# A change to a kernel

A Trainium2 kernel in raw Bass. Each change is traced through the code before it is run; then its result is given, and at the end why.

## The inputs

From the reference program:

~~~python
kernel_name = 'mk_decoder_preln_d2_seqx_r8_a91ad9'
~~~

The reference program's inputs, by name, type and shape:

~~~text
x: float32 [4, 256, 256]
itok_BxS_13_99985: int32 [4, 256]
ctx_2048: float32 [4, 256, 256]
L0_attn_Wq: float32 [256, 256]
L0_attn_bq: float32 [256]
L0_attn_Wk: float32 [64, 256]
L0_attn_bk: float32 [64]
L0_attn_Wv: float32 [64, 256]
L0_attn_bv: float32 [64]
L0_attn_Wo: float32 [256, 256]
L0_attn_bo: float32 [256]
L0_ffn_gate_w: float32 [8, 256]
L0_ffn_w1: float32 [8, 256, 352]
L0_ffn_w2: float32 [8, 176, 256]
L0_ffn_sw1: float32 [176, 256]
L0_ffn_sw2: float32 [176, 256]
L0_ffn_sw3: float32 [256, 176]
L1_attn_in_proj_w: float32 [2112, 256]
L1_attn_conv1d_weight: float32 [1536, 1, 4]
L1_attn_conv1d_bias: float32 [1536]
L1_attn_z_bias: float32 [512]
L1_attn_D: float32 [64]
L1_attn_out_proj_w: float32 [256, 512]
L1_ffn_gate_weight: float32 [8, 256]
L1_ffn_gate_up_weights: float32 [8, 352, 256]
L1_ffn_down_weights: float32 [8, 256, 176]
L1_ffn_shared_gate_up: float32 [704, 256]
L1_ffn_shared_down: float32 [256, 352]
~~~

## The kernel

This version passes the check below. Parts that the changes do not touch are left out, as marked.

~~~python
from contextlib import ExitStack
import numpy as np
import concourse.bass as bass
from concourse import mybir
ALU = mybir.AluOpType
ACT = mybir.ActivationFunctionType
AX = mybir.AxisListType
F32 = mybir.dt.float32
F32R = mybir.dt.float32r
BF16 = mybir.dt.bfloat16
I32 = mybir.dt.int32
U32 = mybir.dt.uint32
P = 128
B, L, D = 4, 256, 256
TOK = B * L
NT = L // P
KD = D // P
# ... lines 18 to 37 left out
DI, NS, NG, NV = 512, 64, 8, 64
PV = DI // NV
CONV = DI + 2 * NG * NS
CT = CONV // P
KS = 4
NB = 12
HG = 4
NHG = NV // HG
PAIRS = CT // 2
BESIDE_C = 8
FIRST_PAIRS = 9
FIRST_SPLITS = (8, 11)
# ... lines 50 to 59 stand in the diff
def schedule(stages):
    steps = []
    after = {s: stages[i + 1] if i + 1 < len(stages) else None for i, s in enumerate(stages)}
# ... lines 63 to 70 left out
        turn(stages[0], b)
    late, last_norm = [], []
    beside_c = BESIDE_C if "D" in stages and stages[stages.index("D") - 1:stages.index("D")] == "C" else 0
# ... lines 74 to 80 stand in the diff
        steps.append(("th", "D", divmod(m, PAIRS)))
        steps.append(("silu", "D", divmod(m, PAIRS)))
    for s in stages:
        steps.append(("switch", s, 0))
        nxt = after[s]
# ... lines 86 to 152 left out
        elif s in "CF":
            for hf in range(2):
# ... lines 155 to 182 left out
                for b in (2 * hf, 2 * hf + 1):
                    norm(s, b)
                    late.append((nxt, b))
        elif s == "D":
            if not beside_c:
                steps.append(("d_init", s, 0))
# ... lines 189 to 239 stand in the diff
                        norm(s, b - 1)
                    if b > 1:
                        turn(nxt, b - 2)
            turn(nxt, B - 2)
# ... lines 244 to 250 stand in the diff
        if kind in ("lt", "m_t", "gate", "cw_t", "dt_in", "at", "dy_t"):
            fill("T", kind, s, i)
        if kind == "dz":
            fill("V", kind, s, i)
        if kind == "acum":
# ... lines 256 to 278 left out
        if kind == "moe" and i[1] < SHARED[s] + ROUTED:
            fill("G", kind, s, *i)
            if i[1] >= SHARED[s]:
                fill("W", kind, s, *i)
        if kind == "b_y":
            fill("Y", s, i)
        if kind == "moe_y":
# ... lines 286 to 301 stand in the diff
            fill("T", kind, s, i)
        if kind == "state" and i % 2 == 1:
            for par in range(2):
                fill("V", kind, s, i, par)
        if kind == "dy":
            fill("V", kind, s, i)
    return at
def decoder(nc, A, out, stages="ABCDEF"):
    steps = schedule(stages)
    at = number(steps)
    with ExitStack() as ctx:
# ... lines 313 to 315 left out
            return ctx.enter_context(nc.psum_tensor(name, [P, 512], F32))
        def sem(name):
            return ctx.enter_context(nc.semaphore(name))
# ... lines 319 to 324 stand in the diff
        CW = bank[4]
        Y = bank[5:7]
        x = sb("x", [P, B * NT, D])
# ... lines 328 to 334 left out
        ident = sb("ident", [P, P])
# ... lines 336 to 361 left out
        win = sb("win", [P, KD, CONV + DI + NV])
        wout = sb("wout", [P, DI // P, D])
# ... lines 364 to 373 left out
        sb("before", [P, BEFORE])
# ... lines 375 to 411 left out
        xs = cut(2 * CT * L).rearrange("p (c i t) -> p c i t", c=2, i=CT)
        zt = cut(DI)
        zs = cut(2 * DI).rearrange("p (c n) -> p c n", c=2)
        NU = B * NT
        ddt = cut(NU * NV)
# ... lines 417 to 427 left out
        Xt = cut(2 * DI).rearrange("p (c n) -> p c n", c=2)
        Bt = cut(DI)
# ... lines 430 to 432 left out
        NM = 8
        M4 = cut(4 * 512).rearrange("p (c n) -> p c n", c=4)
        M = [M4[:, c, :] if c < 4 else early[:, (c - 4) * 512:(c - 3) * 512] for c in range(NM)]
        stt = cut(NG // 2 * NS).rearrange("p (g n) -> p g n", g=NG // 2)
        yo = cut(DI)
        yf = cut(DI)
        yfT = ys.rearrange("p (k q) -> p k q", k=DI // P)
        t_a, t_abs, t_u, t_1u = M[0:4]
        t_max, t_rest = yf, yo
        def sems(names):
            return [sem(n) for n in names.split()]
        x_in, const_in, attn_in, ctx_in, tok_in, gate_in, mix_in, hot_in = sems(
            "x_in const_in attn_in ctx_in tok_in gate_in mix_in hot_in")
        w_in = [sem(f"w_in{i}") for i in range(NW)]
        wh_ready, wl_ready, ah_ready, al_ready, x_split = sems("wh_ready wl_ready ah_ready al_ready x_split")
        w_used, stored, init = sems("w_used stored init")
# ... lines 449 to 454 stand in the diff
            "qk_ready v_copied parts_ready q_stacked stack_ready")
        mp_ready, m_landed, pv_used, attn_added = sems(
            "mp_ready m_landed pv_used attn_added")
        mask_ready, xm_dve, xm_pool, hm_dve, hm_pool, s_ready = sems("mask_ready xm_dve xm_pool hm_dve hm_pool s_ready")
        gsub_ready, gexp_ready, cwp_ready = sems("gsub_ready gexp_ready cwp_ready")
        raw_cleared, conv_done, tanh_ready, xs_ready = sems("raw_cleared conv_done tanh_ready xs_ready")
        z_tanh, halved = sems("z_tanh halved")
        zs_ready, nab_ready, u_ready, w_ready, ln_ready, dt_ready = sems(
            "zs_ready nab_ready u_ready w_ready ln_ready dt_ready")
        ap_ready, decin_ready, dec_ready = sems("ap_ready decin_ready dec_ready")
        rows_landed = [sem(f"rows_landed{i}") for i in range(2)]
        xsp_ready = sem("xsp_ready")
        du_ready, xd_ready, m_ready, m_used, yf_ready = sems("du_ready xd_ready m_ready m_used yf_ready")
# ... lines 468 to 470 left out
        beside_c = sum(k[0] == "din" for k in at["T"])
# ... lines 472 to 483 left out
        def xnT_of(s):
            return xnT[:, turned.index(s) % 2]
# ... lines 486 to 515 left out
        def _(sp):
            for b in range(B):
                sp.dma_start(x[:, NT * b:NT * b + NT, :], x_v[:, NT * b:NT * b + NT, :]).then_inc(x_in, 16)
            for dst, name in ((ident, "ident"), (identb, "identb"), (masks, "masks"), (maskt, "maskt")):
                sp.dma_start(dst[:, :], A[name]).then_inc(const_in, 16)
            for dst, name in ((wqkv, "wqkv"), (wo, "wo"), (rope, "rope")):
                sp.dma_start(dst[:, :, :], A[name]).then_inc(attn_in, 16)
            sp.dma_start(bqkv[:, :], row("bqkv", 384)).then_inc(attn_in, 16)
            sp.dma_start(bo[:, :], row("bo", D)).then_inc(attn_in, 16)
            sp.dma_start(tok32, row("tok", TOK)).then_inc(tok_in, 16)
            sp.dma_start(ctxT[:, :, :, :], A["ctxT"]).then_inc(ctx_in, 16)
            sp.dma_start(ctxn[:, :, :], ctx_v).then_inc(ctx_in, 16)
            sp.dma_start(gatew[:, :, :, :], A["gatew"]).then_inc(gate_in, 16)
            sp.dma_start(iota[:, :], A["iota"]).then_inc(gate_in, 16)
            sp.dma_start(sel[:, :, :], A["sel"]).then_inc(gate_in, 16)
            sp.dma_start(win[:, :, :], A["win"]).then_inc(mix_in, 16)
            sp.dma_start(wout[:, :, :], A["wout"]).then_inc(mix_in, 16)
            sp.dma_start(convw[:, :, :], A["convw"]).then_inc(mix_in, 16)
            sp.dma_start(zb[:, :], row("zb", DI)).then_inc(mix_in, 16)
            sp.dma_start(dskip[:, :], row("dskip", NV)).then_inc(mix_in, 16)
            sp.dma_start(tri[:, :, :], A["tri"]).then_inc(mix_in, 16)
            for kind, s, i in steps:
                if kind == "m_t":
                    k = attn_index(s, i)
                    sp.wait_ge(t_read, at["T"]["m_t", s, i] + 1)
                    if k >= 2:
                        sp.wait_ge(pv_used, 8 * (k - 1))
# ... lines 543 to 545 left out
                elif kind == "switch" and s == "D":
                    if first[s]:
                        sp.wait_ge(*previous(s))
                    sp.wait_ge(attn_in, 80)
                    sp.wait_ge(ctx_in, 32)
                    sp.dma_start(rows_s[3:RR, :, :, :], A["onehot"]).then_inc(hot_in, 16)
                    sp.dma_start(rows_z[0:3, :, :], A["ones3"]).then_inc(hot_in, 16)
                elif kind == "moe" and i[1] < SHARED[s] + ROUTED:
                    k = at["G"]["moe", s, i[0], i[1]] - g_other(s)
                    if k >= NW:
                        sp.wait_ge(wl_ready, k - NW + 1)
                    sp.dma_start(wmoe[:, k % NW, :], A["w" + s][i[1]]).then_inc(w_in[k % NW], 16)
                elif kind == "at":
# ... lines 559 to 565 stand in the diff
                                         ).then_inc(rows_landed[half], 16)
                        sp.dma_start(rows_z[3:3 + 3 * HG, gs_, :], nAT[:, half, :]).then_inc(rows_landed[half], 16)
            for landed, loads in ((x_in, 4), (tok_in, 1), (const_in, 4), (attn_in, 5), (ctx_in, 2), (gate_in, 3), (mix_in, 6)):
                sp.wait_ge(landed, 16 * loads)
            for b in range(B):
                sp.wait_ge(*added(stages[-1], b))
                sp.dma_start(out_v[:, NT * b:NT * b + NT, :], x[:, NT * b:NT * b + NT, :]).then_inc(stored, 16)
            sp.wait_ge(stored, 16 * B)
        @block.gpsimd
        def _(pool):
# ... lines 576 to 582 left out
            for kind, s, i in steps:
# ... lines 584 to 587 left out
                elif kind == "switch" and s in "AE":
                    if first[s]:
                        pool.wait_ge(*previous(s))
                    pool.wait_ge(rstd_ready, B * (first[s] + 1) - (s == "E" and "D" in first))
# ... lines 592 to 620 left out
                elif kind == "lt" and s in "CF":
                    pool.wait_ge(t_read, at["T"]["lt", s, i] + 1)
# ... lines 623 to 627 left out
                    g.tensor_tensor(xl[:, :, cols], xnT_of(s)[:, :, cols], xh[:, :, cols], ALU.subtract).then_inc(x_split, 1)
# ... lines 629 to 632 left out
                elif kind == "b_mask":
                    pool.wait_ge(mask_ready, E0 - 2)
                    pool.wait_ge(t_read, at["T"]["lt", s, 2 * i + 1] + 1)
# ... lines 636 to 645 left out
                elif kind == "d_init":
                    before_d(pool)
                    g.memset(raw[:, :, :, 0:KS - 1], 0.0).then_inc(raw_cleared, 1)
# ... lines 649 to 652 left out
                elif kind == "dt":
                    pool.wait_ge(t_read, at["T"]["dt_in", s, i] + 1)
# ... lines 655 to 658 left out
                    g.tensor_scalar(t_1u, t_u, 1.0, None, ALU.add).then_inc(w_ready, 1)
                    pool.wait_ge(w_ready, 1)
                    link(g.tensor_scalar(t_rest, t_1u, -1.0, None, ALU.add))
# ... lines 662 to 670 stand in the diff
                    if i >= 2:
                        pool.wait_ge(m_used, NHG * (i - 1))
                    x5 = Xt[:, c, :].rearrange("p (j g q w) -> p g j q w", j=HG, g=HG, w=PV)
# ... lines 674 to 676 left out
                    g.tensor_tensor(Du[:, c, :].rearrange("p (h w) -> p h w", w=PV),
                                    Xt[:, c, :].rearrange("p (h w) -> p h w", w=PV),
                                    ddt[:, i * NV:(i + 1) * NV].unsqueeze(2).to_broadcast([P, NV, PV]), ALU.mult).then_inc(du_ready, 1)
                    if c == 0:
                        pool.wait_ge(dec_ready, 1)
                        if i:
                            pool.wait_ge(t_full, at["T"]["state", s, i - 2] + 1)
# ... lines 684 to 687 left out
        def _(act):
# ... lines 689 to 697 left out
            for kind, s, i in steps:
                if kind == "switch":
                    start(s)
                elif kind == "lt":
                    act.wait_ge(t_full, at["T"]["lt", s, i] + 1)
                    a.copy(xnT_of(s)[:, :, i * L:(i + 1) * L], T[:, :].rearrange("p (k q) -> p k q", k=KD)
                           ).then_inc(t_read, 1)
                elif kind == "stack_t":
# ... lines 706 to 708 left out
                    for t in range(NT):
                        for j in (0, 2):
                            n = at["A"]["stack_t", s, i, t, j]
                            act.wait_ge(a_full, n + 1)
# ... lines 713 to 737 left out
                elif kind == "o_t" and s == "A":
                    act.wait_ge(t_full, at["T"]["o_t", s, i] + 1)
                    if i:
                        act.wait_ge(v_full, at["V"]["o", s, i - 1] + 1)
                    a.copy(yT[:, :, :], T[:, :].rearrange("p (k q) -> p k q", k=KD)).then_inc(t_read, 1)
# ... lines 743 to 749 left out
                elif kind == "gate":
                    act.wait_ge(t_full, at["T"]["gate", s, i] + 1)
# ... lines 752 to 754 left out
                    a.copy(lg[:, :, :], T[:, 0:TH * NE].rearrange("p (t e) -> p t e", t=TH)).then_inc(t_read, 1)
                    act.wait_ge(gsub_ready, h + 1)
                    a.activation(g2[:, :, :], g1[:, :, :], ACT.Exp).then_inc(gexp_ready, 1)
                elif kind == "cw_t":
                    act.wait_ge(t_full, at["T"]["cw_t", s, i] + 1)
# ... lines 760 to 762 left out
                    a.copy(cwT[:, :], T[:, :].bitcast(BF16)[0:3 * NE, 0:HALF]).then_inc(t_read, 1)
# ... lines 764 to 769 left out
                elif kind == "w_split":
# ... lines 771 to 774 left out
                    a.copy(wh[:, w % NS_, :], wmoe[:, w % NW, :]).then_inc(wh_ready, 1)
                elif kind == "a_split":
# ... lines 777 to 780 left out
                        act.wait_ge(g_read, n + 1)
                    else:
                        act.wait_ge(cw_read, at["W"]["moe", s, hf, j] + 1)
# ... lines 784 to 799 stand in the diff
                    if b >= 2:
                        act.wait_ge(v_read, at["V"]["state", s, NT * (b - 2) + 1, 1] + 1)
                    pair = bk[:, :].rearrange("p (i t) -> p i t", i=2)
                    for h in range(2):
                        ct = 2 * j + h
                        a.activation(xs[:, b % 2, ct, :], pair[:, h, :], ACT.Identity,
                                     bias=convw[:, ct, KS:KS + 1], scale=convw[:, ct, KS - 1:KS])
                    a.copy(raw[:, m % NRAW, :, KS - 1:], pair).then_inc(read, 1)
                elif kind == "th":
                    b, j = i
                    m = b * (CT // 2) + j
                    act.wait_ge(conv_done, (KS - 1) * (m + 1))
                    if m < beside_c:
                        half = xs[:, b % 2, 2 * j:2 * j + 2, :]
                        a.activation(half, half, ACT.Silu, scale=2.0).then_inc(xs_ready, 1)
                        continue
                    a.activation(raw[:, m % NRAW, :, KS - 1:], xs[:, b % 2, 2 * j:2 * j + 2, :], ACT.Tanh
                                 ).then_inc(tanh_ready, 1)
# ... lines 818 to 824 stand in the diff
                    a.activation(zs[:, i % 2, :], zt[:, :], ACT.Tanh).then_inc(z_tanh, 1)
                elif kind == "dt":
                    act.wait_ge(nab_ready, 1)
                    a.activation(t_u, t_abs, ACT.Exp, scale=-1.0).then_inc(u_ready, 1)
# ... lines 829 to 832 left out
                    a.activation(t_1u, t_abs, ACT.Exp, scale=-1.0).then_inc(ln_ready, 1)
                elif kind == "acum":
                    for k, t in ((0, t_a), (1, t_u)):
                        act.wait_ge(t_full, at["T"]["acum", s, k] + 1)
# ... lines 837 to 843 stand in the diff
                        act.wait_ge(rows_landed[1], 16 * 5 * i)
# ... lines 845 to 883 stand in the diff
                    a.copy(yfT[:, :, :], T[:, :].rearrange("p (k q) -> p k q", k=DI // P)).then_inc(t_read, 1)
        @block.tensor
        def _(pe):
            mm = nc.tensor.matmul
            tr = nc.tensor.transpose
            def t_bank(*key):
                if at["T"][key]:
                    pe.wait_ge(t_read, at["T"][key])
                return T
# ... lines 893 to 897 left out
            def a_bank(*key):
                n = at["A"][key]
                if n >= 3:
                    pe.wait_ge(a_read, n - 2)
                return AR[n % 3]
            def o_bank(*key):
                n = at["O"][key]
# ... lines 905 to 910 stand in the diff
                    bk = o_bank("ssd", s, u)
                    pe.wait_ge(xsp_ready, u + 1)
                pe.wait_ge(m_ready, k + 1)
                bk = O[at["O"]["ssd", s, u] % 2]
                quarter, h = divmod(hg, HG)
                for j in range(HG):
                    ins = mm(bk[j * 32:(j + 1) * 32, quarter * P:(quarter + 1) * P],
                             xsp[u % 2][:, quarter, h, j, :, :].rearrange("p q w -> p (q w)"),
                             M[k % NM][:, j * P:(j + 1) * P], start=(h == 0), stop=(h == HG - 1), skip_group_check=True)
                ins.then_inc(m_used, 1)
            pe.wait_ge(const_in, 64)
            for kind, s, i in steps:
                if kind == "switch":
# ... lines 924 to 930 stand in the diff
                                pe.wait_ge(read, done)
                    if s == "A":
                        pe.wait_ge(attn_in, 80)
# ... lines 934 to 939 left out
                elif kind == "lt":
# ... lines 941 to 947 left out
                    ins.then_inc(t_full, 1)
                elif kind == "qkv_mm" and s == "A":
                    i, t = i
                    pe.wait_ge(t_read, at["T"]["lt", s, i] + 1)
# ... lines 952 to 955 left out
                    ins.then_inc(v_full, 1)
                elif kind == "stack_t":
                    kk = attn_index(s, i)
                    for t in range(NT):
                        pe.wait_ge(q_stacked, NT * kk + t + 1)
                        pe.wait_ge(stack_ready, NT * kk + t + 1)
                        for j in range(3 if s == "A" else 4):
                            heads = 4 if j == 2 and s == "A" else 8
                            bank_of, full = ((a_bank, a_full), (v_bank, v_full))[j % 2]
# ... lines 965 to 968 left out
                            ins.then_inc(full, 1)
                elif kind == "s":
                    b, j = i
                    c = attn_index(s, b) % 2
                    pe.wait_ge(a_read, at["A"]["stack_t", s, b, NT - 1, 2] + 1)
# ... lines 974 to 1116 left out
                elif kind == "moe":
# ... lines 1118 to 1120 left out
                    if j < last:
# ... lines 1122 to 1131 left out
                        for half, full in ((0, g_full), (1, u_full)):
# ... lines 1133 to 1135 left out
                            ins.then_inc(full, 1)
                        if j >= SHARED[s]:
                            m = at["W"]["moe", s, hf, j]
                            if m:
                                pe.wait_ge(cw_read, m)
                            if j == SHARED[s]:
                                pe.wait_ge(t_read, at["T"]["cw_t", s, hf] + 1)
                            mm(CW[:, :], sel[:, j - SHARED[s], :], cwT[:, :], start=True, stop=True).then_inc(cw_full, 1)
                    if j >= DOWN_LAG:
# ... lines 1145 to 1148 left out
                        if j == 0:
                            m = at["Y"][s, 2 * hf]
                            if m:
                                pe.wait_ge(y_read, m)
                        for t in range(TH):
                            for p_, (a_, b_) in enumerate(((ah, wh), (al, wh), (ah, wl))):
                                ins = mm(Y[t // NT][:, (t % NT) * D:(t % NT + 1) * D], a_[:, w % NA, t * P:(t + 1) * P],
                                         b_[:, w % NS_, 2 * KD * P:], start=(j == 0 and t % NT == 0 and p_ == 0),
                                         stop=(j == last - 1 and p_ == 2), skip_group_check=True)
                        ins.then_inc(w_used, 1)
                elif kind == "din":
                    b, j = i
                    if PAIRS * b + j < beside_c:
# ... lines 1162 to 1181 stand in the diff
                    for u in range(NU):
                        for k in range(KD):
                            ins = mm(bk[:, u * NV:(u + 1) * NV], xnT_of(s)[:, k, u * P:(u + 1) * P],
                                     win[:, k, CONV + DI:], start=(k == 0), stop=(k == KD - 1))
                    ins.then_inc(t_full, 1)
                elif kind == "acum":
                    pe.wait_ge(dt_ready, 1)
                    for k in range(2):
                        bk = t_bank("acum", s, k)
                        mm(bk[:, :], tri[:, k, :], t_max, start=True, stop=True).then_inc(t_full, 1)
                elif kind == "at":
                    bk = t_bank("at", s, i)
                    pe.wait_ge(ap_ready, 1)
                    for h in range(2):
                        ins = tr(bk[:, :].bitcast(BF16)[0:RA, h * P:(h + 1) * P],
                                 ap_[:, i, h, :, :, :].rearrange("p j m g -> p (j m g)"), identb[:, :])
                    ins.then_inc(t_full, 1)
# ... lines 1199 to 1209 stand in the diff
                    for g2_ in range(NG // 2):
                        for par in range(2):
                            rows = slice(NS * par, NS * par + NS)
                            ins = mm(banks[par][:, g2_ * P:(g2_ + 1) * P], xs[rows, b % 2, 4 + g2_, c * P:(c + 1) * P],
                                     xs[rows, b % 2, 8 + g2_, c * P:(c + 1) * P], start=True, stop=True)
                            if g2_ == NG // 2 - 1:
                                ins.then_inc(v_full, 1)
                elif kind == "ssd":
                    u, hg = i
                    if hg % GH == 0:
# ... lines 1220 to 1240 stand in the diff
                                 XD[:, g_ * NS:(g_ + 1) * NS], start=True, stop=True)
                    ins.then_inc(t_full, 1)
                elif kind == "state":
                    b = i // NT
                    pe.wait_ge(t_read, at["T"]["state", s, i - 1] + 1)
                    banks = [v_bank("state", s, i, par) for par in range(2)]
                    for g2_ in range(NG // 2):
                        for par in range(2):
# ... lines 1249 to 1251 left out
                            if g2_ == NG // 2 - 1:
                                ins.then_inc(v_full, 1)
                elif kind == "dy_t":
                    bk = t_bank("dy_t", s, i)
                    pe.wait_ge(yf_ready, i + 1)
                    for k in range(DI // P):
                        ins = tr(bk[:, k * P:(k + 1) * P], yf[:, k * P:(k + 1) * P], ident[:, :])
                    ins.then_inc(t_full, 1)
# ... lines 1260 to 1267 stand in the diff
            v = nc.vector
            own = [0]
            def link(ins):
# ... lines 1271 to 1274 left out
            for kind, s, i in steps:
                if kind == "ln":
# ... lines 1277 to 1286 left out
                    if s != "E":
                        m = n - 2
                        if m >= 0 and stages[m // B] != "E":
                            dve.wait_ge(t_full, at["T"]["lt", stages[m // B], m % B] + 1)
# ... lines 1291 to 1294 left out
                elif kind == "qkv_split":
# ... lines 1296 to 1302 left out
                    if s == "A":
# ... lines 1304 to 1306 left out
                        dve.wait_ge(v_full, n + 1)
# ... lines 1308 to 1458 left out
                elif kind == "moe" and i[1] < SHARED[s] + ROUTED:
# ... lines 1460 to 1465 left out
                    if j >= SHARED[s]:
# ... lines 1467 to 1469 left out
                        v.tensor_tensor(act_[:, w % 2, :], act_[:, w % 2, :], CW[:, :], ALU.mult).then_inc(cw_read, 1)
# ... lines 1471 to 1481 left out
                elif kind == "tap":
                    b, j, k = i
                    m = b * (CT // 2) + j
                    if k == 1:
# ... lines 1486 to 1492 stand in the diff
                        ct = 2 * j + h
                        o = xs[:, b % 2, ct, :]
                        ins = v.scalar_tensor_tensor(o, raw[:, m % NRAW, h, KS - 1 - k:KS - 1 - k + L],
                                                     convw[:, ct, KS - 1 - k:KS - k], o, ALU.mult, ALU.add)
                    ins.then_inc(conv_done, 1)
                elif kind == "silu":
                    b, j = i
                    m = b * (CT // 2) + j
                    if m < beside_c:
                        continue
                    dve.wait_ge(tanh_ready, m - beside_c + 1)
# ... lines 1504 to 1514 stand in the diff
                elif kind == "dt":
                    dve.wait_ge(w_ready, 2)
                    dve.wait_ge(ln_ready, 2)
# ... lines 1518 to 1525 left out
                elif kind == "acum":
                    dve.wait_ge(t_read, at["T"]["acum", s, 1] + 1)
# ... lines 1528 to 1537 left out
                    for h in range(2):
                        ins = v.tensor_copy(ap_[:, :, h, :, 1, :], rest[:, :, h])
                    link(ins)
# ... lines 1541 to 1560 stand in the diff
                        dve.wait_ge(v_full, n + 1)
                        o4 = yo.rearrange("p (g j h w) -> p g j h w", g=NG // 2, j=2, w=PV)[:, :, par]
                        e4 = dec[:, i * NV:(i + 1) * NV].rearrange("p (g j h) -> p g j h", g=NG // 2, j=2)[:, :, par]
                        for g_ in range(NG // 2):
# ... lines 1565 to 1571 stand in the diff
                    dve.wait_ge(du_ready, i + 1)
                    dve.wait_ge(zs_ready, i + 1)
                    if i:
                        dve.wait_ge(t_full, at["T"]["dy_t", s, i - 1] + 1)
# ... lines 1576 to 1578 left out
                                    quarters(Du[:, c, :]), ALU.add).then_inc(v_read, 1)
                    dve.wait_ge(v_read, n + 1)
                    if c:
# ... lines 1582 to 1588 stand in the diff
def layouts(inp):
    bf = np.dtype("bfloat16")
    f = {k: np.asarray(v) for k, v in inp.items()}
# ... lines 1592 to 1654 left out
~~~

## The check

Each version is built for the chip and then run in the instruction-level simulator with its race detector on. The run must end, and the outputs must be finite and agree with the reference within bounds. A version can fail by a data race, a semaphore race, a deadlock, NaN or inf, wrong values, a read of memory that it has not written, or a refusal by the build. The simulator fills memory that was never written with NaN and refuses most reads of bytes that still belong to an earlier tile.

## Change 1, to the kernel above

~~~diff
--- before.py
+++ after.py
@@ -50,10 +50,16 @@
 LATER_SPLITS = (4, 8)
 REST = 1
 SECOND_SPLITS = (6, 10)
-LAST_UNIT = (5, "y_t"), (7, "dy_t"), (9, "dy")
-NEXT_UNIT = (6, "at"), (8, "dz"), (10, "zs"), (12, "xt"), (13, "cb")
-PAIR_AT = 1, 4, 9
 LAG = 5
+MUL_LAG = 2
+UNIT_SLOTS = ((0, "cb", 0), (3, "state", 0), (3, "at", 1), (6, "y_t", -1), (7, "dz", 1), (8, "dz2", 1), (9, "dy_t", -1),
+              (12, "dy", -1), (13, "dy2", -1), (14, "xt", 1), (15, "xt1", 1),
+              (4, "atc", 1), (5, "ysc", -1), (7, "stc", 0), (10, "yfc", -1), (11, "zth", 1), (15, "xtc", 1), (15, "xtp", 1),
+              (16, "xt1c", 1),
+              (1, "cbc", 0), (4, "yo", 0), (7, "yfs", -1), (9, "zt", 1), (12, "zsm", 1), (14, "dx", -1))
+PAIR_SLOTS = (((1, "din"), (2, "din2"), (3, "ev"), (5, 1), (6, 2), (8, 3), (9, "th"), (10, "silu")),
+              ((4, "din"), (5, "din2"), (6, "ev"), (9, 1), (10, 2), (11, 3), (12, "th"), (13, "silu")),
+              ((10, "din"), (11, "din2"), (12, "ev"), (13, 1), (14, 2), (15, 3), (16, "th"), (18, "silu")))
 RR = 3 + 3 * HG
 GH = NHG // 2
 RA = HG * 3 * GH
@@ -74,7 +80,7 @@
     if stages[0] == "B":
         steps.append(("tokens", "B", 0))
     def din(m):
-        steps.append(("din", "D", divmod(m, PAIRS)))
+        steps.extend((kind, "D", divmod(m, PAIRS)) for kind in ("din", "din2", "ev"))
     def taps(m):
         steps.extend(("tap", "D", (*divmod(m, PAIRS), k)) for k in range(1, KS))
     def silu(m):
@@ -189,51 +195,53 @@
             while late:
                 turn(*late.pop(0))
             steps.append(("dt_in", s, 0))
-            chain = ["dt", "acum", "at", "ddt"]
+            chain = ["dt", "acum", "at", "atc", "ddt"]
             for m in range(beside_c, FIRST_PAIRS):
                 din(m)
                 if m > beside_c:
                     silu(m - 1)
                 if m == beside_c:
-                    steps.append(("dz", s, 0))
+                    steps.extend((kind, s, 0) for kind in ("dz", "dz2", "zt"))
                 taps(m)
                 if chain:
                     steps.append((chain.pop(0), s, 0))
             silu(FIRST_PAIRS - 1)
-            if beside_c:
-                steps.append(("cb", s, 0))
             steps.extend((kind, s, 0) for kind in chain)
-            for kind in ("zs", "xt") + (() if beside_c else ("cb",)):
-                steps.append((kind, s, 0))
+            steps.extend((kind, s, 0) for kind in ("zth", "zsm", "xt", "xtc", "xtp", "xt1", "xt1c"))
             units = B * NT
+            slots = {}
+            def put(slot, kind, key):
+                slots.setdefault(slot, []).append((kind, s, key))
             for u in range(units + 1):
+                for p, kind, other in UNIT_SLOTS:
+                    v = u + other
+                    if not 0 <= v < units or (other == 1 and v == 0):
+                        continue
+                    if kind == "state" and v % 2 == 0:
+                        p += 3
+                    if (kind in ("stc", "xt1", "xt1c") and v % 2) or (kind == "yo" and v % 2 == 0):
+                        continue
+                    put(NHG * u + p, kind, v)
+                for n, marks in enumerate(PAIR_SLOTS):
+                    pair = divmod(FIRST_PAIRS + len(PAIR_SLOTS) * u + n, PAIRS)
+                    for p, kind in marks:
+                        if pair[0] < B:
+                            put(NHG * u + p, "tap" if kind in (1, 2, 3) else kind, (*pair, kind) if kind in (1, 2, 3) else pair)
+            for slot in range(NHG * (units + 1)):
+                u, p = divmod(slot, NHG)
+                if u < units:
+                    steps.append(("ssd", s, (u, p)))
+                if 0 <= slot - LAG < NHG * units:
+                    steps.append(("scan", s, divmod(slot - LAG, NHG)))
+                if 0 <= slot - MUL_LAG < NHG * units:
+                    steps.append(("mul", s, divmod(slot - MUL_LAG, NHG)))
+                steps.extend(slots.get(slot, []))
+                if u < units:
+                    steps.append(("exp", s, (u, p)))
+                if nxt == "E" and u == units - 1 and p in FIRST_SPLITS:
+                    steps.extend((kind, nxt, (0, FIRST_SPLITS.index(p))) for kind in ("qkv_split", "q_rest"))
                 b, c = divmod(u, NT)
-                beside = {}
-                if u:
-                    for hg, kind in LAST_UNIT:
-                        beside[hg] = [(kind, s, u - 1)]
-                if u < units:
-                    beside.setdefault(0, []).append(("state", s, u))
-                for n, hg in enumerate(PAIR_AT):
-                    pair = divmod(FIRST_PAIRS + len(PAIR_AT) * u + n, PAIRS)
-                    if pair[0] < B:
-                        beside.setdefault(hg, []).append(("din", s, pair))
-                        for k in range(1, KS):
-                            beside.setdefault(hg + k, []).append(("tap", s, (*pair, k)))
-                        beside.setdefault(hg + KS, []).append(("th", s, pair))
-                        beside.setdefault(hg + KS + 1, []).append(("silu", s, pair))
-                if u + 1 < units:
-                    for hg, kind in NEXT_UNIT:
-                        beside.setdefault(hg, []).append((kind, s, u + 1))
-                for hg in range(NHG if u < units else LAST_UNIT[-1][0] + 1):
-                    if u < units:
-                        steps.append(("ssd", s, (u, hg)))
-                    elif hg == 0:
-                        steps.append(("ssd_end", s, units))
-                    steps.extend(beside.get(hg, []))
-                    if nxt == "E" and u == units - 1 and hg in FIRST_SPLITS:
-                        steps.extend((kind, nxt, (0, FIRST_SPLITS.index(hg))) for kind in ("qkv_split", "q_rest"))
-                if c == 0 and b:
+                if p == NHG - 1 and c == 0 and b:
                     if b == B and nxt == "E":
                         last_norm.append(("ln", nxt, b - 1))
                     else:
@@ -244,7 +252,7 @@
             late.append((nxt, B - 1))
     return steps
 def number(steps):
-    at = {r: {} for r in "TVAOGWY"}
+    at = {r: {} for r in "TVAOGWYRS"}
     def fill(ring, *key):
         at[ring][key] = len(at[ring])
     for place, (kind, s, i) in enumerate(steps):
@@ -286,16 +294,16 @@
             for b in (2 * i, 2 * i + 1):
                 fill("Y", s, b)
         if kind == "din":
-            fill("A" if ("switch", s, 0) in steps[:place] else "T", kind, s, *i)
+            fill("R" if ("switch", s, 0) in steps[:place] else "T", kind, s, *i)
         if kind == "xt":
-            fill("A", kind, s, i, 0)
-            if i % 2 == 0:
-                fill("A", kind, s, i, 1)
+            fill("R", kind, s, i)
+        if kind == "xt1":
+            fill("T", kind, s, i)
         if kind == "cb":
             for par in range(2):
                 fill("V", kind, s, i, par)
         if kind == "ssd":
-            fill("A", kind, s, *i)
+            fill("S", kind, s, *i)
             if i[1] == 0:
                 fill("O", kind, s, i[0])
         if kind == "state" and i % 2 == 0:
@@ -319,6 +327,8 @@
         bank = [ps(f"bank{i}") for i in range(8)]
         V = bank[0:2]
         AR = [bank[2], bank[3], bank[6]]
+        S = bank[2:4]
+        R = bank[6]
         O = bank[4:6]
         T = bank[7]
         G = bank[0:4]
@@ -449,6 +459,7 @@
         dv, ac, pl = sems("dv ac pl")
         t_full, t_read, v_full, v_read, a_full, a_read, o_read = sems(
             "t_full t_read v_full v_read a_full a_read o_read")
+        e_full, e_read, r_full, r_read = sems("e_full e_read r_full r_read")
         g_full, u_full, g_read, cw_full, cw_read, y_full, y_read = sems("g_full u_full g_read cw_full cw_read y_full y_read")
         ve_ready, rstd_ready, xn_ready = sems("ve_ready rstd_ready xn_ready")
         qk_ready, v_copied, parts_ready, q_stacked, stack_ready = sems(
@@ -559,7 +570,7 @@
                     sp.wait_ge(t_read, at["T"]["at", s, i] + 1)
                     for half in range(2):
                         if i:
-                            sp.wait_ge(a_full, at["A"]["ssd", s, i - 1, GH * (half + 1) - 1] + 1)
+                            sp.wait_ge(e_full, at["S"]["ssd", s, i - 1, GH * (half + 1) - 1] + 1)
                         gs_ = slice(GH * half, GH * half + GH)
                         for j in range(HG):
                             sp.dma_start(rows_s[0:3, j, gs_, :], AT[3 * GH * j:3 * GH * (j + 1), half, :]
@@ -662,9 +673,9 @@
                     g.tensor_tensor(t_u, t_u, t_rest, ALU.subtract).then_inc(w_ready, 1)
                     g.memset(xsp[0], 0.0)
                     link(g.memset(xsp[1], 0.0))
-                elif kind == "xt":
+                elif kind == "xtp":
                     c = i % 2
-                    pool.wait_ge(a_read, at["A"]["xt", s, i, 0] + 1)
+                    pool.wait_ge(r_read, at["R"]["xt", s, i] + 1)
                     pool.wait_ge(dt_ready, 2)
                     if i >= 2:
                         pool.wait_ge(yf_ready, i - 1)
@@ -784,16 +795,15 @@
                     if w >= NA:
                         act.wait_ge(w_used, w - NA + 1)
                     a.copy(ah[:, w % NA, :], act_[:, w % 2, :]).then_inc(ah_ready, 1)
-                elif kind == "din":
+                elif kind == "ev":
                     b, j = i
                     m = b * (CT // 2) + j
                     if m < beside_c:
                         act.wait_ge(t_full, at["T"]["din", s, b, j] + 1)
                         bk, read = T, t_read
                     else:
-                        n = at["A"]["din", s, b, j]
-                        act.wait_ge(a_full, n + 1)
-                        bk, read = AR[n % 3], a_read
+                        act.wait_ge(r_full, at["R"]["din", s, b, j] + 1)
+                        bk, read = R, r_read
                     if m >= NRAW:
                         act.wait_ge(xs_ready, m - NRAW + 1)
                     act.wait_ge(halved, 1)
@@ -818,7 +828,7 @@
                 elif kind == "dt_in":
                     act.wait_ge(t_full, at["T"]["dt_in", s, i] + 1)
                     a.copy(t_a, T[:, :]).then_inc(t_read, 1)
-                elif kind == "zs":
+                elif kind == "zth":
                     act.wait_ge(v_read, at["V"]["dz", s, i] + 1)
                     if i >= 2:
                         act.wait_ge(yf_ready, i - 1)
@@ -837,7 +847,7 @@
                         a.copy(t, T[:, :]).then_inc(t_read, 1)
                     act.wait_ge(decin_ready, 1)
                     a.activation(dec, dec, ACT.Exp).then_inc(dec_ready, 1)
-                elif kind == "at":
+                elif kind == "atc":
                     act.wait_ge(t_full, at["T"]["at", s, i] + 1)
                     if i:
                         act.wait_ge(rows_landed[0], 16 * 5 * i)
@@ -845,39 +855,36 @@
                     src = T[:, :].bitcast(BF16)[0:RA, 0:2 * P].rearrange("p (i s) -> p i s", i=2)
                     a.copy(AT[:, :, :], src)
                     a.activation(nAT[:, :, :], src, ACT.Copy, scale=-1.0).then_inc(t_read, 1)
-                elif kind == "xt":
-                    n = at["A"]["xt", s, i, 0]
-                    act.wait_ge(a_full, n + 1)
+                elif kind == "xtc":
+                    act.wait_ge(r_full, at["R"]["xt", s, i] + 1)
                     if i >= 2:
                         act.wait_ge(xsp_ready, i - 1)
                         act.wait_ge(du_ready, i - 1)
                         act.wait_ge(xd_ready, (i - 2) // 2 + 1)
-                    a.copy(Xt[:, i % 2, :], AR[n % 3][:, :]).then_inc(a_read, 1)
-                    if i % 2 == 0:
-                        n = at["A"]["xt", s, i, 1]
-                        act.wait_ge(a_full, n + 1)
-                        if i:
-                            act.wait_ge(t_full, at["T"]["state", s, i - 2] + 1)
-                        a.copy(Bt, AR[n % 3][:, :]).then_inc(a_read, 1)
-                elif kind == "ssd":
+                    a.copy(Xt[:, i % 2, :], R[:, :]).then_inc(r_read, 1)
+                elif kind == "xt1c":
+                    act.wait_ge(t_full, at["T"]["xt1", s, i] + 1)
+                    if i:
+                        act.wait_ge(t_full, at["T"]["state", s, i - 2] + 1)
+                    a.copy(Bt, T[:, :]).then_inc(t_read, 1)
+                elif kind == "exp":
                     u, hg = i
-                    n = at["A"]["ssd", s, u, hg]
                     k = NHG * u + hg
-                    act.wait_ge(a_full, n + 1)
+                    act.wait_ge(e_full, k + 1)
                     if k >= NM:
                         act.wait_ge(m_used, k - NM + 1)
-                    a.activation(M[k % NM], AR[n % 3][:, :], ACT.Exp).then_inc(a_read, 1)
-                elif kind == "state" and i % 2 == 0:
+                    a.activation(M[k % NM], S[k % 2][:, :], ACT.Exp).then_inc(e_read, 1)
+                elif kind == "stc":
                     act.wait_ge(t_full, at["T"]["state", s, i] + 1)
                     if i:
                         act.wait_ge(v_full, at["V"]["state", s, i - 1, 1] + 1)
                     a.copy(stt[:, :, :], T[:, 0:NG // 2 * NS].rearrange("p (g n) -> p g n", g=NG // 2)).then_inc(t_read, 1)
-                elif kind == "y_t" and s == "D":
+                elif kind == "ysc":
                     act.wait_ge(m_used, NHG * (i + 1))
                     if i:
                         act.wait_ge(v_full, at["V"]["dy", s, i - 1] + 1)
                     a.copy(ys, O[at["O"]["ssd", s, i] % 2][:, :]).then_inc(o_read, 1)
-                elif kind == "dy_t":
+                elif kind == "yfc":
                     act.wait_ge(t_full, at["T"]["dy_t", s, i] + 1)
                     if i:
                         act.wait_ge(v_full, at["V"]["dy", s, i - 1] + 1)
@@ -905,6 +912,15 @@
                 if n >= 2:
                     pe.wait_ge(o_read, n - 1)
                 return O[n % 2]
+            def s_bank(*key):
+                n = at["S"][key]
+                if n >= 2:
+                    pe.wait_ge(e_read, n - 1)
+                return S[n % 2]
+            def r_bank(*key):
+                if at["R"][key]:
+                    pe.wait_ge(r_read, at["R"][key])
+                return R
             def scan(s, u, hg):
                 k = NHG * u + hg
                 if hg == 0:
@@ -924,7 +940,7 @@
                     if first[s] and s != "C":
                         pe.wait_ge(*previous(s))
                         for ring, read in (("V", v_read), ("A", a_read), ("O", o_read), ("G", g_read),
-                                           ("W", cw_read), ("Y", y_read)):
+                                           ("W", cw_read), ("Y", y_read), ("S", e_read), ("R", r_read)):
                             done = sum(1 for key in at[ring] if stage_of(ring, key) in first
                                        and first[stage_of(ring, key)] < first[s])
                             if done:
@@ -1162,20 +1178,26 @@
                         pe.wait_ge(mix_in, 96)
                         bk, full = t_bank("din", s, b, j), t_full
                     else:
-                        bk, full = a_bank("din", s, b, j), a_full
+                        bk, full = r_bank("din", s, b, j), r_full
                     pe.wait_ge(t_read, at["T"]["lt", s, b] + 1)
-                    for h in range(2):
-                        ct = 2 * j + h
-                        for k in range(KD):
-                            ins = mm(bk[:, h * L:(h + 1) * L], win[:, k, ct * P:(ct + 1) * P],
-                                     xnT_of(s)[:, k, b * L:(b + 1) * L], start=(k == 0), stop=(k == KD - 1))
+                    for k in range(KD):
+                        mm(bk[:, 0:L], win[:, k, 2 * j * P:(2 * j + 1) * P],
+                           xnT_of(s)[:, k, b * L:(b + 1) * L], start=(k == 0), stop=(k == KD - 1))
+                elif kind == "din2":
+                    b, j = i
+                    bk, full = (T, t_full) if PAIRS * b + j < beside_c else (R, r_full)
+                    ct = 2 * j + 1
+                    for k in range(KD):
+                        ins = mm(bk[:, L:2 * L], win[:, k, ct * P:(ct + 1) * P],
+                                 xnT_of(s)[:, k, b * L:(b + 1) * L], start=(k == 0), stop=(k == KD - 1))
                     ins.then_inc(full, 1)
                 elif kind == "dz":
                     bk = v_bank("dz", s, i)
-                    for k in range(KD):
-                        ins = mm(bk[:, :], xnT_of(s)[:, k, i * P:(i + 1) * P], win[:, k, CONV:CONV + DI],
-                                 start=(k == 0), stop=(k == KD - 1))
-                    ins.then_inc(v_full, 1)
+                    mm(bk[:, :], xnT_of(s)[:, 0, i * P:(i + 1) * P], win[:, 0, CONV:CONV + DI],
+                       start=True, stop=False, skip_group_check=True)
+                elif kind == "dz2":
+                    mm(V[at["V"]["dz", s, i] % 2][:, :], xnT_of(s)[:, 1, i * P:(i + 1) * P], win[:, 1, CONV:CONV + DI],
+                       start=False, stop=True, skip_group_check=True).then_inc(v_full, 1)
                 elif kind == "dt_in":
                     bk = t_bank("dt_in", s, i)
                     pe.wait_ge(t_read, at["T"]["lt", s, B - 1] + 1)
@@ -1199,11 +1221,15 @@
                 elif kind == "xt":
                     b, c = divmod(i, NT)
                     pe.wait_ge(xs_ready, (CT // 2) * (b + 1))
-                    for part in range(2 if c == 0 else 1):
-                        bk = a_bank("xt", s, i, part)
-                        for k in range(4):
-                            ins = tr(bk[:, k * P:(k + 1) * P], xs[:, b % 2, 4 * part + k, c * P:(c + 1) * P], ident[:, :])
-                        ins.then_inc(a_full, 1)
+                    bk = r_bank("xt", s, i)
+                    for k in range(4):
+                        ins = tr(bk[:, k * P:(k + 1) * P], xs[:, b % 2, k, c * P:(c + 1) * P], ident[:, :])
+                    ins.then_inc(r_full, 1)
+                elif kind == "xt1":
+                    bk = t_bank("xt1", s, i)
+                    for k in range(4):
+                        ins = tr(bk[:, k * P:(k + 1) * P], xs[:, i // NT % 2, 4 + k, 0:P], ident[:, :])
+                    ins.then_inc(t_full, 1)
                 elif kind == "cb":
                     b, c = divmod(i, NT)
                     banks = [v_bank("cb", s, i, par) for par in range(2)]
@@ -1220,21 +1246,17 @@
                         if u == 0 and hg == 0:
                             pe.wait_ge(hot_in, 32)
                         pe.wait_ge(rows_landed[hg // GH], 16 * 5 * (u + 1))
-                    bk = a_bank("ssd", s, u, hg)
+                    bk = s_bank("ssd", s, u, hg)
                     mm(bk[:, :], identb[:, :], maskt[:, :].unsqueeze(1).to_broadcast([P, HG, P]),
                        start=True, stop=False, skip_group_check=True)
                     mm(bk[:, :], rows_z[:, hg, :], rows_s[:, :, hg, :], start=False, stop=True,
-                       skip_group_check=True).then_inc(a_full, 1)
-                    k = NHG * u + hg - LAG
-                    if k >= 0:
-                        scan(s, *divmod(k, NHG))
-                elif kind == "ssd_end":
-                    for k in range(NHG * i - LAG, NHG * i):
-                        scan(s, *divmod(k, NHG))
+                       skip_group_check=True).then_inc(e_full, 1)
+                elif kind == "scan":
+                    scan(s, *i)
                 elif kind == "state" and i % 2 == 0:
                     bk = t_bank("state", s, i)
                     pe.wait_ge(xd_ready, i // 2 + 1)
-                    pe.wait_ge(a_read, at["A"]["xt", s, i, 1] + 1)
+                    pe.wait_ge(t_read, at["T"]["xt1", s, i] + 1)
                     for g_ in range(NG):
                         lo = NS * (g_ % 2)
                         ins = mm(bk[lo:lo + NS, (g_ // 2) * NS:(g_ // 2 + 1) * NS], Bt[:, g_ * NS:(g_ + 1) * NS],
@@ -1260,8 +1282,12 @@
                 elif kind == "dy":
                     bk = v_bank("dy", s, i)
                     pe.wait_ge(t_read, at["T"]["dy_t", s, i] + 1)
-                    for k in range(DI // P):
-                        ins = mm(bk[:, 0:D], yfT[:, k, :], wout[:, k, :], start=(k == 0), stop=(k == DI // P - 1))
+                    for k in range(DI // P // 2):
+                        mm(bk[:, 0:D], yfT[:, k, :], wout[:, k, :], start=(k == 0), stop=False, skip_group_check=True)
+                elif kind == "dy2":
+                    for k in range(DI // P // 2, DI // P):
+                        ins = mm(V[at["V"]["dy", s, i] % 2][:, 0:D], yfT[:, k, :], wout[:, k, :],
+                                 start=False, stop=(k == DI // P - 1), skip_group_check=True)
                     ins.then_inc(v_full, 1)
         @block.vector
         def _(dve):
@@ -1486,7 +1512,7 @@
                         if m < beside_c:
                             dve.wait_ge(t_read, at["T"]["din", s, b, j] + 1)
                         else:
-                            dve.wait_ge(a_read, at["A"]["din", s, b, j] + 1)
+                            dve.wait_ge(r_read, at["R"]["din", s, b, j] + 1)
                     else:
                         dve.wait_ge(conv_done, (KS - 1) * m + k - 1)
                     for h in range(2):
@@ -1504,11 +1530,13 @@
                     half = xs[:, b % 2, 2 * j:2 * j + 2, :]
                     v.scalar_tensor_tensor(half, raw[:, m % NRAW, :, KS - 1:], 1.0, half, ALU.add, ALU.mult
                                            ).then_inc(xs_ready, 1)
-                elif kind == "dz":
+                elif kind == "zt":
                     n = at["V"]["dz", s, i]
+                    if i >= 1:
+                        dve.wait_ge(zs_ready, i)
                     dve.wait_ge(v_full, n + 1)
                     v.scalar_tensor_tensor(zt[:, :], V[n % 2][:, :], 0.5, zb[:, :], ALU.mult, ALU.add).then_inc(v_read, 1)
-                elif kind == "zs":
+                elif kind == "zsm":
                     dve.wait_ge(z_tanh, i + 1)
                     v.scalar_tensor_tensor(zs[:, i % 2, :], zs[:, i % 2, :], 1.0, zt[:, :], ALU.add, ALU.mult
                                            ).then_inc(zs_ready, 1)
@@ -1541,20 +1569,20 @@
                     for h in range(2):
                         ins = v.tensor_tensor(ap_[:, :, h, :, 2, :], rest[:, :, h], ap_[:, :, h, :, 1, :], ALU.subtract)
                     ins.then_inc(ap_ready, 1)
-                elif kind == "cb":
+                elif kind == "cbc":
                     for par in range(2):
                         n = at["V"]["cb", s, i, par]
                         dve.wait_ge(v_full, n + 1)
                         v.tensor_copy(CBs[:, i % 2, par:NG:2, :], V[n % 2][:, :].rearrange("p (g s) -> p g s", g=NG // 2)
                                       ).then_inc(v_read, 1)
-                elif kind == "ssd":
+                elif kind == "mul":
                     u, hg = i
                     if hg == 0:
                         dve.wait_ge(v_read, at["V"]["cb", s, u, 1] + 1)
-                    dve.wait_ge(a_read, at["A"]["ssd", s, u, hg] + 1)
+                    dve.wait_ge(e_read, NHG * u + hg + 1)
                     m = M[(NHG * u + hg) % NM].rearrange("p (h z) -> p h z", h=HG)
                     v.tensor_tensor(m, m, CBs[:, u % 2, hg // (NV // NG):NG:NG // HG, :], ALU.mult).then_inc(m_ready, 1)
-                elif kind == "state" and i % 2 == 1:
+                elif kind == "yo":
                     dve.wait_ge(dec_ready, 1)
                     for par in range(2):
                         n = at["V"]["state", s, i, par]
@@ -1565,7 +1593,7 @@
                             ins = v.tensor_tensor(o4[:, g_], V[n % 2][:, g_ * NS:(g_ + 1) * NS].rearrange("p (h w) -> p h w", w=PV),
                                                   e4[:, g_].unsqueeze(2).to_broadcast([P, NG, PV]), ALU.mult)
                         ins.then_inc(v_read, 1)
-                elif kind == "y_t":
+                elif kind == "yfs":
                     b, c = divmod(i, NT)
                     n = at["V"]["y_t", s, i]
                     dve.wait_ge(v_full, n + 1)
@@ -1582,7 +1610,7 @@
                         dve.wait_ge(v_read, at["V"]["state", s, i, 1] + 1)
                         link(v.tensor_tensor(yf, yf, yo, ALU.add))
                     v.tensor_tensor(yf, yf, zs[:, c, :], ALU.mult).then_inc(yf_ready, 1)
-                elif kind == "dy":
+                elif kind == "dx":
                     n = at["V"]["dy", s, i]
                     dve.wait_ge(v_full, n + 1)
                     v.tensor_tensor(x[:, i, :], x[:, i, :], V[n % 2][:, 0:D], ALU.add).then_inc(v_read, 1)
~~~

### Trace

1. Diff, in order.
 - Constants: MUL_LAG, UNIT_SLOTS and PAIR_SLOTS replace the old unit tables.
 - `din()` emits din, din2, ev. The chain gains atc, and the prologue uses dz/dz2/zt, zth, zsm, xt/xtc/xtp, xt1/xt1c.
 - The unit loop becomes a slot loop over 16·9 slots emitting ssd, scan, mul, list, exp.
 - `number`: new rings R and S; xt1 goes to T.
 - PSUM: S = banks 2,3; R = bank 6. Semaphores: e_full, e_read, r_full, r_read.
 - SP: the rows WAR wait moves to e_full. Pool: xtp waits r_read.
 - ACT: ev, zth, atc, xtc, xt1c, exp, stc, ysc, yfc.
 - PE: s_bank and r_bank, switch waits for S and R, split din, dz and dy, xt1, scan.
 - DVE: tap on r_read, zt with a zs_ready wait, zsm, cbc, mul, yo, yfs, dx.

2. Constants: NHG = 64/4 = 16, GH = 8, units = 8, CT = 1536/128 = 12, PAIRS = 6. Slots run 0 to 143. scan(7,15) falls at 127+5 = 132 and mul(7,15) at 129; both are inside the range, so nothing is dropped. The `b, c` block is inside the slot loop and fires at p = 15 for u = 2, 4, 6, 8, as before.

3. Ring S. ssd(k) takes bank k%2, and `if n >= 2: pe.wait_ge(e_read, n - 1)` means exp(k-2) is done. exp(k) reads `S[k % 2]` after e_full k+1. Trips: k=0 and 1 do not wait; k=19 needs e_read 18, from exp(17), issued two slots earlier; k=127 needs 126. One writer per semaphore increments in order. ACT and PE never share a bank at one time.

4. M slots. exp(k) waits m_used k-7, i.e. scan(k-8), issued at slot k-3. mul(k) at slot k+2 waits e_read k+1. scan(k) at slot k+5 waits m_ready k+1. Every awaited step lies at an earlier slot, so eight M buffers suffice.

5. Ring R. Order per unit: din 1, 4, 10 and xt 14; reads ev 3, 6, 12 and xtc 15. `r_bank` waits r_read for all earlier entries. din2 takes R with no wait, but it follows its own din with no R user between (slots 1-2, 4-5, 10-11). Does din2's start=True harm din's half? The Trainium skill's PSUM page says first_mm clears bits, not data, and din's half is already a finished group. Harmless.

6. Split accumulations: dz at 7 and dz2 at 8. A start in the same V bank between them would clear the bits. V users are cb 0, odd state 3, y_t 6, dz 7, dy 12; none lies between 7 and 8, nor between 12 and 13. Bank choice uses the same at["V"] number. KD = 2 gives dz k=0 and dz2 k=1; DI//P = 4 gives dy k 0,1 and dy2 k 2,3. Full sums, and v_full comes only from the second part.

7. V order. Writes: cb(u) two, state(u) two if odd, y_t(u-1), dz(u+1), dy(u-1). DVE reads: cbc 1, yo 4, yfs 7, zt 9, dx 14: same order. cb(u+1,1) needs the read of dy(u-1), dx at 14, two slots earlier. At u=0 y_t and dy are skipped on both sides. In the prologue dz(0) precedes cb(0). Counts agree.

8. T order. Writes: at 3, even state 6, dy_t 9, xt1 15 (odd u); reads: atc 4, stc 7, yfc 10, xt1c 16. The turn adds no lt here, since the stage after D is E. xt1(u+1) is read at slot 0 of unit u+1, before that unit's at. ACT reads follow PE writes.

9. Does any ACT wait point ahead? ev of pair 12 (b=2) sits at u=1 slot 3 and waits v_read of state(1, par 1), whose yo is at slot 4. DVE must reach yo without the blocked ACT: before it come mul(1,1) and mul(1,2), needing e_read 18 and 19, from exp(1,1) and exp(1,2) at slots 1 and 2, already issued. PE reaches state(1) at slot 3: ssd(1,3) needs e_read 18, scan(0,14) needs m_ready 15 from slot 16. Its t_read of state(0) came at u=0 slot 7. So yo runs and ev resumes. Pair 18 at u=3 repeats the pattern with state(3). No cycle there. The wait also covers cb(1) and state(1) reads of xs[0], since PE matmuls complete in order.

10. Taps use `conv_done, (KS - 1) * m + k - 1`, so pairs must not interleave: 5,6,8 then 9,10,11 then 13,14,15. They do not. th at 9, 12, 16 and silu at 10, 13, 18 are monotone. NRAW is in a left-out line; at most two pairs are between ev and silu at once, as under the old offsets.
 xs_ready for xt(2), needing 12: pair 11's silu is at u=1 slot 2, xt(2) at u=1 slot 14. xt(6) at u=5 slot 14 needs 24: pair 23's silu is at u=5 slot 2. cb and xt1 have no such wait but follow xt on PE.

11. Aliased ys/yfT. ysc(u-1) slot 5 waits m_used 16u (last scan at slot 4) and v_full of dy(u-2), now dy2. yfc at 10 overwrites ys after t_full of dy_t, which follows y_t on PE. dy starts after t_read. Ordered by those waits.

12. zt is single. zt(i) waits `zs_ready, i`, so zsm(i-1) and hence zth(i-1) have finished. zth(i) waits yf_ready i-1, yfs(i-2) at slot 7 against zth at 11. zs parity is protected.

13. Xt, Bt, XD. xtc keeps its xsp, du and xd waits; Bt is overwritten after t_full of state(i-2) and read after `t_read, at["T"]["xt1", s, i] + 1`. xtp waits r_read of xt. scan(u,0) waits xsp_ready u+1, from slot 15 of unit u-1. stc waits for the odd state that reads stt.

14. CBs: cbc(u) at slot 1 writes parity u%2; mul(u-1,15), same slot, reads the other. mul(u,0) at slot 2 waits v_read of cb(u,1). yo(u) at slot 4 does not cross an odd yfs: yfs(u-1) has even index and skips yo.

15. O: scan(u,0) at slot 5 needs the o_read from ysc(u-2). SP rows: half 1 of at(u+1) waits e_full of ssd(u,15); ssd(u+1,8) awaits its landing. atc(u+1) at slot 4 of u needs the landings of at(u), released by ssd(u-1,15). No cycle.

16. Stage changes. D's first S and R uses follow the D switch waits on A, G, W and Y, since earlier din pairs stay in T. E's switch now waits e_read and r_read totals too. `stage_of`, `added` and `previous` are in left-out lines and carry no verdict.

17. No failure found. The riskiest access is ev's write of xs[b%2] during unit 1 or 3, closed by `act.wait_ge(v_read, at["V"]["state", s, NT * (b - 2) + 1, 1] + 1)` with yo reachable. The forecast is a pass; leftover risk lies in unprinted lines that may name old kinds or A-ring keys.

Verdict before the run: it passes the check (chance of passing: 84 in 100).

### Result

The version passed the check. It also gave the right result on a Trainium2 chip.

## Why change 1 passed

A near version deadlocked:

~~~text
DeadlockException: Deadlock detected!
simulate(): machine quiescent with 19 timeline(s) still parked — deadlock:
  Core 0: ACT waits for PE, PE waits for ACT.
  Core 0: ACT is stuck at I-1334 (TensorCopy, kernel.py:871): t_full (Sem122) is 40 and must be >=
~~~

From that version to this one:

~~~diff
--- before.py
+++ after.py
@@ -196,5 +196,5 @@
                 turn(*late.pop(0))
             steps.append(("dt_in", s, 0))
-            chain = ["dt", "acum", "at", "ddt"]
+            chain = ["dt", "acum", "at", "atc", "ddt"]
             for m in range(beside_c, FIRST_PAIRS):
                 din(m)
@@ -206,6 +206,4 @@
                 if chain:
                     steps.append((chain.pop(0), s, 0))
-                    if steps[-1][0] == "at":
-                        steps.append(("atc", s, 0))
             silu(FIRST_PAIRS - 1)
             steps.extend((kind, s, 0) for kind in chain)
~~~

The place that could break is the prologue's transposes for unit 0. The slot table cannot supply their copy: `atc` is listed with offset 1, and `u` starts at 0, so `v = u + other` starts at 1 and unit 0 never gets an `atc` there. It must come from the prologue, and `chain = ["dt", "acum", "at", "atc", "ddt"]` puts it there wherever the chain is emptied.

The near version appended `atc` only inside the pair loop, after a popped `at`. With D after C, `beside_c` is 8 and `FIRST_PAIRS` is 9, so the loop makes one trip and pops only `dt`. `acum`, `at` and `ddt` then come from `steps.extend((kind, s, 0) for kind in chain)`, with no `atc`. ACT never reads bank T after the `at` transposes, so `t_read` stays one short. PE's next T user, `xt1` for unit 0, waits in `t_bank`. ACT waits for that transpose's `t_full`.

The message shows this circle, with ACT stuck on a TensorCopy at `t_full` 40. Counting through the hunk, with the near version's two extra lines, places it at `a.copy(Bt, T[:, :])`. That PE's half is the `xt1` wait is likely, since the message does not name it. The deciding rule comes from the code: each T entry needs exactly one counted read.

The trace in hindsight. Step 8 comes nearest: it lists `at` 3 with `atc` 4 and closes ring T for the slot loop. It does not cover unit 0, whose `atc` comes only from the chain; step 1 notes "The chain gains atc" and nothing later counts it. The real risk was therefore left open. Steps 3, 4 and 9 recount correctly: `e_read` 18 for k=19, `scan(k-8)` at slot k-3, pair 12 in unit 1. Step 7 rests on the unprinted `v_bank`, step 8 on the unprinted `turn`, step 10 on the unprinted `NRAW`, and step 16 on unprinted helpers. The pass settles those doubts for the simulator, and the correct chip result supports them for that run.

To carry over. When one step kind is split into a producer and a copy that releases its bank, count both for the first unit on every path that emits the producer. Include the path where a short loop leaves most of a chain to a later `extend`.
